# A change to a kernel

A Trainium2 kernel in Tile for eight cores. Each change is traced through the code before it is run; then its result is given, and at the end why.

## The inputs

From the reference program:

~~~python
kernel_name = 'mk_seq_postln_d1_jaxref_r8_d7400a'
~~~

The reference program's inputs, by name, type and shape, before any split over the cores:

~~~text
L0_attn_x: bfloat16 [4, 512, 128]
L0_attn_qkv_w: bfloat16 [384, 128]
L0_attn_qkv_b: bfloat16 [384]
L0_attn_fc_w: bfloat16 [128, 128]
L0_attn_fc_b: bfloat16 [128]
L0_ffn_w1_w: bfloat16 [512, 128]
L0_ffn_w1_s: bfloat16 [512]
L0_ffn_w2_w: bfloat16 [512, 128]
L0_ffn_w2_s: bfloat16 [512]
L0_ffn_h1_w: bfloat16 [512, 512]
L0_ffn_h1_s: bfloat16 [512]
L0_ffn_h2_w: bfloat16 [512, 512]
L0_ffn_h2_s: bfloat16 [512]
L0_ffn_w3_w: bfloat16 [128, 512]
L0_ffn_w3_s: bfloat16 [128]
~~~

## The kernel

This version passes the check below.

~~~python
import contextlib
import math
import concourse.bass as bass
import concourse.tile as tile
from concourse import mybir
from concourse.libnrt import ArmIdentity
from concourse.kernels.custom_comms.operand import get_peer_info
AF = mybir.ActivationFunctionType
OP = mybir.AluOpType
AX = mybir.AxisListType
ENG = mybir.EngineType
F32 = mybir.dt.float32
BF = mybir.dt.bfloat16
SCALE = 8 ** -0.5
EPS = 1e-5
SHIFT = 70.0 / SCALE
ARMS = 128
def input_shard_spec():
    return {"L0_attn_x": (("core_a", "core_b"), None, None)}
def _rank_addr(arm, r):
    want = arm.logical - arm.logical % 8 + r
    for k in range(ARMS):
        a = ArmIdentity(k, n=ARMS)
        if a.logical == want and a.pa.rid == arm.pa.rid:
            return a.pa
    raise ValueError(want)
def kernel(tc, ins, outs):
    nc = tc.nc
    out = outs[0]
    with tc.sbuf_pool(name="cst", bufs=1) as cst, tc.sbuf_pool(name="wrk", bufs=2) as wrk, \
            tc.sbuf_pool(name="pp", bufs=3) as pp, \
            tc.psum_pool(name="ps", bufs=2) as ps:
        order = {ENG.PE, ENG.Activation, ENG.DVE, ENG.Pool, ENG.SP}
        k = _Kernel(tc, nc, ins, cst, wrk, ps, pp)
        with tc.manual_schedule(engines=order):
            k.start()
        with contextlib.ExitStack() as spool:
            k.pss = spool.enter_context(tc.psum_pool(name="pss", bufs=2))
            with tc.manual_schedule(engines=order):
                k.front()
            with tc.manual_schedule(engines={ENG.Activation}):
                k.attend()
                spool.close()
                nc.gpsimd.memset(k.every[:], 0.0)
                with tc.collective(replica_groups=[list(range(8))], shared_outs=[k.every[:]], sems=1) as cc, \
                        tc.psum_pool(name="pst", bufs=4, reuse_waits="tile") as k.pst:
                    k.cc = cc
                    k.tail()
        o2 = out[:, :, :].rearrange("b (r p t) e -> p (b r) t e", r=2, p=128)
        nc.sync.dma_start(out=o2, in_=k.every[:])
class _Kernel:
    def __init__(self, tc, nc, ins, cst, wrk, ps, pp):
        self.tc, self.nc, self.ins, self.cst, self.wrk, self.ps, self.pp = tc, nc, ins, cst, wrk, ps, pp
    def c(self, shape, name, dt=BF):
        return self.cst.tile(shape, dt, name=name)
    def ld(self, eng, shape, name, src):
        t = self.c(shape, name)
        eng.dma_start(out=t[:], in_=src)
        return t
    def start(self):
        nc, ins, g, v = self.nc, self.ins, self.nc.gpsimd, self.nc.vector
        self.hb = nc.tensor.partition_id() % 2
        x = ins["L0_attn_x"]
        self.xk = self.ld(nc.sync, [128, 2, 2, 128], "xk", x[0, :, :].rearrange("(h p t) d -> p h t d", h=2, p=128))
        self.wn = self.ld(nc.scalar, [128, 3, 128], "wn", ins["L0_attn_qkv_w"][:, :].rearrange("(c p) d -> p c d", p=128))
        nc.scalar.preload_act_table_set("natural_log_exp_and_others")
        col = lambda n: ins[n].rearrange("(p o) -> p o", p=128)
        wv4 = lambda n: ins[n][:, :].rearrange("(p c) d -> p c d", c=4)
        self.brow0 = self.ld(nc.sync, [1, 384], "brow0", ins["L0_attn_qkv_b"].rearrange("(o e) -> o e", o=1))
        self.wsrc, self.ssrc = {}, {}
        for n, full in (("1", "w1"), ("2", "w2"), ("h1", "h1"), ("h2", "h2")):
            wide = 512 if n[0] == "h" else 128
            self.ssrc[n] = self.ld(nc.sync, [128, 4], "s" + n, col(f"L0_ffn_{full}_s"))
            self.wsrc[n] = self.ld(nc.sync, [128, 4, wide], "n" + n, wv4(f"L0_ffn_{full}_w"))
        self.ssrc["3"] = self.ld(nc.sync, [128, 1], "s3", col("L0_ffn_w3_s"))
        self.wsrc["3"] = self.ld(nc.sync, [128, 512], "n3", ins["L0_ffn_w3_w"][:, :])
        self.vb = self.c([128, 1], "vb")
        nc.sync.dma_start(out=self.vb[:], in_=ins["L0_attn_qkv_b"].rearrange("(h s j) -> h j s", s=3, j=8)[:, :, 2])
        self.fcw = self.ld(nc.sync, [128, 128], "fcw", ins["L0_attn_fc_w"][:, :])
        self.fcb = self.ld(nc.sync, [128, 1], "fcb", col("L0_attn_fc_b"))
        self.zz = self.c([128, 512], "zz")
        v.memset(self.zz[:], 0.0)
        self.wTp = self.c([128, 2, 8, 32], "wTp")
        v.memset(self.wTp[:], 0.0)
        self.bpad = self.c([1, 8, 32], "bpad")
        v.memset(self.bpad[:], 0.0)
        v.memset(self.bpad[:, :, 16:18], -SHIFT)
        self.one1 = self.c([1, 256], "one1")
        v.memset(self.one1[:], 1.0)
        self.every = self.c([128, 8, 2, 128], "every")
        self.mine = self.c([128, 2, 128], "mine")
        self.ident = ident = self.c([128, 128], "ident")
        g.memset(ident[:], 0.0)
        hm = self.c([128, 4, 2], "hm", F32)
        g.memset(hm[:], 1.0)
        spr = self.c([128, 4, 2], "spr", F32)
        g.memset(spr[:], 0.0)
        self.selN = self.c([128, 4, 32], "selN")
        g.memset(self.selN[:], 0.0)
        g.affine_select(out=ident[:], in_=ident[:], compare_op=OP.not_equal, fill=1.0, base=0,
                        pattern=[[-1, 128]], channel_multiplier=1)
        g.affine_select(out=hm[:], in_=hm[:], compare_op=OP.is_ge, fill=0.0, base=0,
                        pattern=[[-32, 4], [-8, 2]], channel_multiplier=1)
        g.affine_select(out=hm[:], in_=hm[:], compare_op=OP.is_ge, fill=0.0, base=7,
                        pattern=[[32, 4], [8, 2]], channel_multiplier=-1)
        g.affine_select(out=spr[:], in_=spr[:], compare_op=OP.not_equal, fill=1.0, base=-16,
                        pattern=[[-32, 4], [-1, 2]], channel_multiplier=1)
        g.tensor_copy(self.selN[:, :, 16:18], hm[:])
        self.tiny = self.c([128, 1], "tiny", F32)
        g.memset(self.tiny[:], 1e-30)
        self.eps = self.c([128, 1], "eps", F32)
        g.memset(self.eps[:], EPS)
        self.nhalf = self.c([128, 1], "nhalf", F32)
        g.memset(self.nhalf[:], -0.5)
        self.vaug = self.c([128, 4, 16, 9], "vaug")
        g.memset(self.vaug[:, :, :, 8:9], 1.0)
        self.onesd = self.c([128, 128], "onesd")
        g.memset(self.onesd[:], 1.0 / 128)
        hs = self.c([128, 4, 2], "hs", F32)
        v.tensor_tensor(hs[:], hm[:], spr[:], op=OP.add)
        self.mk = self.c([128, 2, 2], "mk", F32)
        v.tensor_reduce(out=self.mk[:].rearrange("p i j -> p (i j)"),
                        in_=hs[:].rearrange("p (r i) j -> p (i j) r", r=2), axis=AX.X, op=OP.add)
        self.kneg = self.c([128, 1], "kneg", F32)
        v.tensor_reduce(out=self.kneg[:], in_=spr[:].rearrange("p g j -> p (g j)"), axis=AX.X, op=OP.add, negate=True)
        self.rb = self.c([128, 1], "rb", F32)
        v.tensor_scalar(self.rb[:], self.kneg[:], 1.0, -200.0, op0=OP.add, op1=OP.mult)
    def dummy(self, k, n=256):
        for _ in range(k):
            self.nc.tensor.matmul(self.dm[:, 0:n], lhsT=self.zz[:, 0:128], rhs=self.zz[:, 0:n], start=True, stop=True)
    def front(self):
        nc, ps, wrk, v, a, pe = self.nc, self.ps, self.wrk, self.nc.vector, self.nc.scalar, self.nc.tensor
        ident, wTp, vaug = self.ident, self.wTp, self.vaug
        self.sp, self.pt, self.o, self.x1T, self.ab, self.on, self.y, self.oT = {}, {}, {}, {}, {}, {}, {}, {}
        self.dm = ps.tile([128, 512], F32, name="dm", tag="o")
        pe.matmul(self.dm[:, 0:256], lhsT=self.zz[:, 0:128], rhs=self.zz[:, bass.ds(self.hb * 256, 256)], start=True, stop=True)
        self.dummy(3)
        xp = ps.tile([128, 512], BF, name="xp", tag="m")
        for i in range(4):
            pe.transpose(xp[:, i * 128:(i + 1) * 128], self.xk[:, i // 2, i % 2, :], ident[:])
        self.xT = xT = self.c([128, 512], "xT")
        v.tensor_copy(xT[:], xp[:])
        wp = ps.tile([128, 384], BF, name="wp", tag="m")
        for i in range(3):
            pe.transpose(wp[:, i * 128:(i + 1) * 128], self.wn[:, i, :], ident[:])
        wpv = wp[:].rearrange("d (h a s j) -> d s h a j", a=2, s=3, j=8)
        v.tensor_copy(wTp[:, 1, :, 0:16].rearrange("d h (a j) -> d h a j", a=2), wpv[:, 1])
        a.copy(wTp[:, 0, :, 0:16].rearrange("d h (a j) -> d h a j", a=2), wpv[:, 0])
        v.tensor_copy(self.bpad[:, :, 0:16].rearrange("o h (a j) -> o h a j", a=2),
                      self.brow0[:].rearrange("o (h a s j) -> o s h a j", a=2, s=3, j=8)[:, 0])
        self.dummy(1)
        wTv = self.c([128, 128], "wTv")
        a.copy(wTv[:].rearrange("d (h j) -> d h j", j=8), wp[:].rearrange("d (h s j) -> d s h j", s=3, j=8)[:, 2])
        kT = self.kT = [self.c([128, 512], f"kT{i}") for i in range(2)]
        qm = self.qm = [[self.c([128, 2, 2, 128], f"qm{i}{t}") for t in range(2)] for i in range(2)]
        selN = self.selN[:].rearrange("p g r -> p (g r)")
        def projk(i, dst):
            pe.matmul(dst, lhsT=wTp[:, 1, 4 * i:4 * i + 4].rearrange("d g r -> d (g r)"), rhs=xT[:], start=True, stop=True)
        def projq(i, dst):
            pe.matmul(dst, lhsT=self.bpad[:, 4 * i:4 * i + 4].rearrange("o g r -> o (g r)"), rhs=self.one1[:], start=True, stop=False)
            pe.matmul(dst, lhsT=wTp[:, 0, 4 * i:4 * i + 4].rearrange("d g r -> d (g r)"),
                      rhs=xT[:, bass.ds(self.hb * 256, 256)], start=False, stop=True)
        def qfin(i, t, src, ct):
            xq = wrk.tile([128, 128], BF, name=f"xq{i}{t}", tag="xq")
            v.tensor_tensor(xq[:], src, ct, op=OP.add)
            for gi in range(2):
                for j in range(2):
                    v.tensor_scalar(qm[i][t][:, gi, j], xq[:], self.mk[:, gi, j:j + 1], None, op0=OP.mult)
        qsq = [self.c([128, 256], f"qsq{i}") for i in range(2)]
        ksq = [self.c([128, 512], f"ksq{i}") for i in range(2)]
        k2 = [self.c([128, 1], f"k2{i}", F32) for i in range(2)]
        kp0 = self.pss.tile([128, 2, 512], F32, name="kp0", tag="s")
        qp0 = ps.tile([128, 256], F32, name="qp0", tag="o")
        projk(0, kp0[:, 0])
        projq(0, qp0[:])
        a.activation(ksq[0][:], kp0[:, 0], AF.Square)
        a.activation(qsq[0][:], qp0[:], AF.Square)
        v.tensor_scalar(kT[0][:], kp0[:, 0], self.kneg[:], None, op0=OP.add)
        kn = ps.tile([128, 512], F32, name="kn0", tag="m")
        pe.matmul(kn[:], lhsT=selN, rhs=ksq[0][:], start=True, stop=True)
        qn0 = ps.tile([128, 256], F32, name="qn0", tag="m")
        pe.matmul(qn0[:], lhsT=selN, rhs=qsq[0][:], start=True, stop=True)
        v.tensor_reduce(out=k2[0][:], in_=kn[:], axis=AX.X, op=OP.max)
        lq = self.c([128, 128], "lq", F32)
        a.activation(lq[:], qn0[:, 0:128], AF.Ln, bias=self.tiny[:], scale=k2[0][:])
        ct = self.c([128, 128], "ct")
        a.activation(ct[:], lq[:], AF.Exp, bias=self.rb[:], scale=0.5)
        self.dummy(9)
        vp = self.pss.tile([128, 2, 512], F32, name="vp", tag="s")
        for kt in range(4):
            pe.matmul(vp[:, 0, kt * 128:(kt + 1) * 128], lhsT=xT[:, kt * 128:(kt + 1) * 128], rhs=wTv[:], start=True, stop=True)
        self.dummy(6)
        qfin(0, 0, qp0[:, 0:128], ct[:])
        self.consts2()
        self.S(0)
        self.dummy(1)
        self.S(1)
        v.tensor_copy(vaug[:, :, :, 0:8], vp[:, 0].rearrange("p (k h j) -> p k h j", k=4, j=8))
        qk = self.c([128, 128], "qk", F32)
        v.tensor_scalar(qk[:], qn0[:, 128:256], k2[0][:], 1e-30, op0=OP.mult, op1=OP.add)
        self.attend = lambda: self._attend(locals_)
        locals_ = dict(qk=qk, k2=k2, qsq=qsq, ksq=ksq, kT=kT, projk=projk, projq=projq, qfin=qfin, qp0=qp0, selN=selN)
    def _attend(self, d):
        nc, ps, wrk, v, a, pe = self.nc, self.ps, self.wrk, self.nc.vector, self.nc.scalar, self.nc.tensor
        qk, k2, qsq, ksq, kT, projk, projq, qfin, qp0, selN = (d[n] for n in "qk k2 qsq ksq kT projk projq qfin qp0 selN".split())
        cr = self.c([128, 128], "cr")
        qk1 = self.c([128, 256], "qk1", F32)
        cr1 = self.c([128, 256], "cr1")
        def guard_t1_ln():
            a.activation(qk[:], qk[:], AF.Ln)
        def guard_t1_act():
            a.activation(cr[:], qk[:], AF.Exp, bias=self.rb[:], scale=0.5)
        def k1():
            self.kp1 = ps.tile([128, 512], F32, name="kp1", tag="m")
            projk(1, self.kp1[:])
            v.tensor_scalar(kT[1][:], self.kp1[:], self.kneg[:], None, op0=OP.add)
            v.tensor_tensor(ksq[1][:], kT[1][:], kT[1][:], op=OP.mult)
        def qf01():
            qfin(0, 1, qp0[:, 128:256], cr[:])
        def q1():
            self.qp1 = ps.tile([128, 256], F32, name="qp1", tag="m")
            projq(1, self.qp1[:])
            v.tensor_copy(self.qs1[:], self.qp1[:])
        self.qs1 = self.c([128, 256], "qs1", F32)
        def q1_act():
            a.activation(qsq[1][:], self.qs1[:], AF.Square)
        def kn1():
            kn_ = ps.tile([128, 512], F32, name="kn1", tag="m")
            pe.matmul(kn_[:], lhsT=selN, rhs=ksq[1][:], start=True, stop=True)
            v.tensor_reduce(out=k2[1][:], in_=kn_[:], axis=AX.X, op=OP.max)
        def qn1():
            qn_ = ps.tile([128, 256], F32, name="qn1", tag="m")
            pe.matmul(qn_[:], lhsT=selN, rhs=qsq[1][:], start=True, stop=True)
            v.tensor_scalar(qk1[:], qn_[:], k2[1][:], 1e-30, op0=OP.mult, op1=OP.add)
        def guard_s1_ln():
            a.activation(qk1[:], qk1[:], AF.Ln)
        def guard_s1_act():
            a.activation(cr1[:], qk1[:], AF.Exp, bias=self.rb[:], scale=0.5)
        def qfin1():
            qfin(1, 0, self.qs1[:, 0:128], cr1[:, 0:128])
            qfin(1, 1, self.qs1[:, 128:256], cr1[:, 128:256])
        h = lambda n, c: (lambda: self.hprep(n, c))
        acts = {0: guard_t1_ln, 1: guard_t1_act, 2: q1_act, 4: guard_s1_ln, 5: guard_s1_act}
        fill = {
            0: [k1], 1: [qf01, q1, lambda: self.w12prep(0)], 2: [kn1, lambda: self.w12prep(1)], 3: [qn1, h("h1", 0)], 4: [h("h1", 1)],
            5: [qfin1, h("h1", 2)], 6: [h("h1", 3)], 7: [h("h2", 0)], 8: [h("h2", 1)], 9: [h("h2", 2)],
            10: [h("h2", 3)], 11: [self.fcprep, self.bprep, lambda: self.norm(0), lambda: self.ypre(0)],
            12: [lambda: self.fc(0), self.w3prep], 13: [lambda: self.ln1(0)], 14: [lambda: self.x1t(0)],
        }
        for n in range(16):
            self.EX(n)
            if n in acts:
                acts[n]()
            if n + 2 < 16:
                self.S(n + 2)
            self.AV(n)
            self.dummy_o(n, 2 if n < 5 else 1)
            for f in fill.get(n, []):
                f()
    def tail(self):
        a = self.nc.scalar
        a.preload_act_table_set("gelu_and_others")
        self.norm(1)
        self.ypre(1)
        self.l12(0)
        self.fc(1)
        g0 = self.glu(0)
        self.ln1(1)
        p0 = self.hl(0, "h1", g0)
        self.x1t(1)
        self.l12(1)
        r0 = self.gelu(0, "h1", p0)
        g1 = self.glu(1)
        p0 = self.hl(0, "h2", r0)
        r0 = self.gelu(0, "h2", p0)
        p1 = self.hl(1, "h1", g1)
        f0 = self.fin(0, r0)
        r1 = self.gelu(1, "h1", p1)
        self.ln2(0, f0)
        p1 = self.hl(1, "h2", r1)
        r1 = self.gelu(1, "h2", p1)
        f1 = self.fin(1, r1)
        self.ln2(1, f1)
        self.send()
    def consts2(self):
        g, s = self.nc.gpsimd, self
        s.cen = s.c([128, 128], "cen")
        g.tensor_scalar(s.cen[:], s.ident[:], 1.0 / 128, None, op0=OP.subtract)
        s.cen2 = s.c([128, 128], "cen2")
        g.tensor_scalar(s.cen2[:], s.cen[:], 2.0, None, op0=OP.mult)
        s.wt, s.ws = {}, {}
        for n, cs, extra in (("1", 4, 1.0), ("2", 4, 0.5), ("h1", 4, 1.0), ("h2", 4, 1.0), ("3", 1, 1.0)):
            f = s.c([128, cs], f"sf{n}", F32)
            g.tensor_copy(f[:], s.ssrc[n][:])
            src = s.wsrc[n]
            w = s.ws[n] = s.c(list(src.shape), f"ws{n}")
            for k in range(cs):
                sl = (slice(None), k) if cs > 1 else (slice(None),)
                g.tensor_scalar(w[sl], src[sl], f[:, k:k + 1], extra, op0=OP.mult, op1=OP.mult)
    chunks = [(t, st, gp, kp) for st in range(2) for t in range(2) for gp in range(2) for kp in range(2)]
    def S(self, n):
        t, st, gi, kp = self.chunks[n]
        sp = self.sp[n] = self.pss.tile([128, 2, 2, 2, 128], F32, name=f"s{n}", tag="s")
        for kk in range(2):
            for b in range(2):
                r = 64 * b
                k0 = (2 * kp + kk) * 128
                self.nc.tensor.matmul(sp[:, b, kk], lhsT=self.kT[st][r:r + 64, k0:k0 + 128],
                                      rhs=self.qm[st][t][r:r + 64, gi], start=True, stop=True)
    def EX(self, n):
        self.pt[n] = self.pp.tile([128, 2, 2, 2, 128], BF, name=f"p{n}", tag="p")
        self.nc.scalar.activation(self.pt[n][:], self.sp[n][:], AF.Exp, scale=SCALE)
    def AV(self, n):
        t, st, gi, kp = self.chunks[n]
        if t not in self.o:
            self.o[t] = self.ps.tile([128, 512], F32, name=f"o{t}", tag="o")
        ov = self.o[t][:, 0:144].rearrange("p (h j) -> p h j", j=9)
        for kk in range(2):
            for b in range(2):
                for j in range(2):
                    h = 8 * st + 2 * (2 * b + gi) + j
                    kt = 2 * kp + kk
                    self.nc.tensor.matmul(ov[:, h], lhsT=self.pt[n][:, b, kk, j], rhs=self.vaug[:, kt, h],
                                          start=(kt == 0 and h == 0), stop=(kt == 3), skip_group_check=True)
    def dummy_o(self, n, k=1):
        t = self.chunks[n][0]
        for _ in range(k):
            self.nc.tensor.matmul(self.o[t][:, 144:512], lhsT=self.zz[:, 0:128], rhs=self.zz[:, 0:368],
                                  start=False, stop=False, skip_group_check=True)
    def fcprep(self):
        nc, ps = self.nc, self.ps
        fp = ps.tile([128, 128], F32, name="fp", tag="m")
        nc.tensor.matmul(fp[:], lhsT=self.fcw[:], rhs=self.cen[:], start=True, stop=True)
        fcT = self.wt["fc"] = self.c([128, 128], "fcT")
        nc.vector.tensor_copy(fcT[:], fp[:])
    def bprep(self):
        nc, ps = self.nc, self.ps
        bp = ps.tile([1, 128], F32, name="bp", tag="m")
        nc.tensor.matmul(bp[:], lhsT=self.vb[:], rhs=self.wt["fc"][:], start=True, stop=False)
        nc.tensor.matmul(bp[:], lhsT=self.fcb[:], rhs=self.cen[:], start=False, stop=True)
        self.brow = self.c([1, 128], "brow")
        nc.vector.tensor_copy(self.brow[:], bp[:])
    def w12prep(self, i):
        nc = self.nc
        if i == 0:
            self.p12 = self.ps.tile([128, 2, 4, 128], BF, name="p12", tag="m")
        for c in range(4):
            nc.tensor.transpose(self.p12[:, i, c], self.ws["12"[i]][:, c, :], self.ident[:])
        if i == 1:
            w = self.wt["12"] = self.c([128, 2, 4, 128], "T12")
            nc.vector.tensor_copy(w[:], self.p12[:])
    def hprep(self, name, c):
        nc = self.nc
        if c == 0:
            self.wt[name] = self.c([128, 4, 4, 128], f"T{name}")
        if c % 2 == 0:
            self.ph = self.ps.tile([128, 4, 2, 128], BF, name=f"p{name}{c}", tag="m")
        sv = self.ws[name][:, c, :].rearrange("o (i k) -> o k i", k=4)
        for k in range(4):
            nc.tensor.transpose(self.ph[:, k, c % 2], sv[:, k], self.ident[:])
        if c % 2 == 1:
            nc.vector.tensor_copy(self.wt[name][:, :, c - 1:c + 1, :], self.ph[:])
    def w3prep(self):
        nc = self.nc
        p = self.ps.tile([128, 4, 128], F32, name="p3", tag="m")
        sv = self.ws["3"][:].rearrange("o (i k) -> o k i", k=4)
        for k in range(4):
            nc.tensor.matmul(p[:, k], lhsT=sv[:, k], rhs=self.cen[:], start=True, stop=True)
        w = self.wt["3"] = self.c([128, 4, 128], "T3")
        nc.vector.tensor_copy(w[:], p[:])
    def norm(self, t):
        nc, wrk, ps = self.nc, self.wrk, self.ps
        ov = self.o[t][:, 0:144].rearrange("p (h j) -> p h j", j=9)
        rc = wrk.tile([128, 16, 1], F32, name=f"rc{t}", tag="rc")
        nc.vector.reciprocal(rc[:], ov[:, :, 8:9])
        on = wrk.tile([128, 16, 8], BF, name=f"on{t}", tag="on")
        nc.vector.tensor_tensor(on[:], ov[:, :, 0:8], rc[:].to_broadcast([128, 16, 8]), op=OP.mult)
        self.on[t] = on
    def ypre(self, t):
        nc, ps = self.nc, self.ps
        y = self.y[t] = ps.tile([128, 129], F32, name=f"y{t}", tag="m")
        nc.vector.memset(y[:, 128:129], (128 * EPS) ** 0.5)
        nc.tensor.matmul(y[:, 0:128], lhsT=self.xT[:, bass.ds(self.hb * 256 + t * 128, 128)], rhs=self.cen2[:], start=True, stop=False)
        nc.tensor.matmul(y[:, 0:128], lhsT=self.one1[:, 0:128], rhs=self.brow[:], start=False, stop=False)
    def fc(self, t):
        nc, wrk, ps = self.nc, self.wrk, self.ps
        tp = ps.tile([128, 128], BF, name=f"tp{t}", tag="m")
        nc.tensor.transpose(tp[:], self.on[t][:].rearrange("p h j -> p (h j)"), self.ident[:])
        oT = wrk.tile([128, 128], BF, name=f"oT{t}", tag="oT")
        nc.vector.tensor_copy(oT[:], tp[:])
        nc.tensor.matmul(self.y[t][:, 0:128], lhsT=oT[:], rhs=self.wt["fc"][:], start=False, stop=True)
    def rstd(self, t, y, nm):
        nc, wrk = self.nc, self.wrk
        j2 = wrk.tile([128, 129], BF, name=f"j{nm}{t}", tag="j2")
        ss = wrk.tile([128, 1], F32, name=f"ss{nm}{t}", tag="ss")
        nc.scalar.activation(j2[:], y[:], AF.Square, scale=128 ** -0.5, accum_out=ss[:])
        rs = wrk.tile([128, 1], F32, name=f"rs{nm}{t}", tag="rs")
        nc.gpsimd.tensor_tensor(rs[:], ss[:], self.nhalf[:], op=OP.pow)
        return rs
    def ln1(self, t):
        nc, wrk = self.nc, self.wrk
        if t == 0:
            st = wrk.tile([128, 6], F32, name="st", tag="st")
            nc.vector.bn_stats(st[:], self.y[t][:, 0:128])
            mv = wrk.tile([128, 2], F32, name="mv", tag="mv")
            nc.vector.bn_aggr(mv[:], st[:])
            nc.vector.tensor_scalar(mv[:, 1:2], mv[:, 1:2], EPS, None, op0=OP.add)
            rs = wrk.tile([128, 1], F32, name="rs0", tag="rs")
            nc.gpsimd.tensor_tensor(rs[:], mv[:, 1:2], self.nhalf[:], op=OP.pow)
        else:
            rs = self.rstd(t, self.y[t], "a")
        self.x1 = wrk.tile([128, 128], BF, name=f"x1{t}", tag="x1")
        nc.vector.tensor_scalar(self.x1[:], self.y[t][:, 0:128], rs[:], None, op0=OP.mult)
    def x1t(self, t):
        nc, wrk, ps = self.nc, self.wrk, self.ps
        tp = ps.tile([128, 128], BF, name=f"xtp{t}", tag="m")
        nc.tensor.transpose(tp[:], self.x1[:], self.ident[:])
        self.x1T[t] = wrk.tile([128, 128], BF, name=f"x1T{t}", tag="x1T")
        nc.vector.tensor_copy(self.x1T[t][:], tp[:])
    def l12(self, t):
        self.ab[t] = []
        for hf in range(2):
            ab = self.pst.tile([128, 2, 2, 128], F32, name=f"ab{t}{hf}", tag="t")
            for i in range(2):
                for c in range(2):
                    self.nc.tensor.matmul(ab[:, i, c], lhsT=self.wt["12"][:, i, 2 * hf + c], rhs=self.x1T[t][:],
                                          start=True, stop=True)
            self.ab[t].append(ab)
    def glu(self, t):
        nc, wrk = self.nc, self.wrk
        gts = []
        for hf in range(2):
            ab = self.ab[t][hf]
            th = wrk.tile([128, 2, 128], F32, name=f"th{t}{hf}", tag=f"th{hf}")
            u = wrk.tile([128, 2, 128], F32, name=f"u{t}{hf}", tag=f"u{hf}")
            gt = wrk.tile([128, 2, 128], BF, name=f"g{t}{hf}", tag=f"g{hf}")
            nc.scalar.activation(th[:], ab[:, 0], AF.Tanh, scale=0.5)
            nc.vector.scalar_tensor_tensor(out=u[:], in0=th[:], scalar=1.0, in1=ab[:, 0], op0=OP.add, op1=OP.mult)
            nc.vector.tensor_tensor(gt[:], u[:], ab[:, 1], op=OP.mult)
            gts.append(gt)
        return gts
    def hl(self, t, name, src):
        ps = [self.pst.tile([128, 2, 128], F32, name=f"h{name}{t}{hf}", tag="t") for hf in range(2)]
        for ks, hf in (((0, 1), 0), ((0, 1), 1), ((2, 3), 0), ((2, 3), 1)):
            for k in ks:
                for c in range(2):
                    self.nc.tensor.matmul(ps[hf][:, c], lhsT=self.wt[name][:, k, 2 * hf + c],
                                          rhs=src[k // 2][:, k % 2], start=(k == 0 and c == 0),
                                          stop=(k == 3), skip_group_check=True)
        return ps
    def gelu(self, t, name, p):
        rs = []
        for hf in range(2):
            r = self.wrk.tile([128, 2, 128], BF, name=f"r{name}{t}{hf}", tag=f"r{name}{hf}")
            self.nc.scalar.activation(r[:], p[hf][:], AF.Gelu)
            rs.append(r)
        return rs
    def fin(self, t, src):
        nc = self.nc
        f = self.ps.tile([128, 129], F32, name=f"f{t}", tag="o")
        nc.vector.memset(f[:, 128:129], (128 * EPS) ** 0.5)
        nc.tensor.matmul(f[:, 0:128], lhsT=self.x1T[t][:], rhs=self.cen[:], start=True, stop=False)
        for k in range(4):
            nc.tensor.matmul(f[:, 0:128], lhsT=src[k // 2][:, k % 2], rhs=self.wt["3"][:, k], start=False, stop=(k == 3))
        return f
    def ln2(self, t, f):
        nc, wrk = self.nc, self.wrk
        rs = self.rstd(t, f, "b")
        nc.vector.tensor_scalar(self.mine[:, t], f[:, 0:128], rs[:], None, op0=OP.mult)
    def send(self):
        tc, cc, every, mine = self.tc, self.cc, self.every, self.mine
        for arm in tc.SwitchCoreId([ENG.Pool, ENG.DVE], n=ARMS):
            r = arm.logical % 8
            if r != 0:
                pi = get_peer_info(arm.pa, _rank_addr(arm, 0))
                cc.remote_dma(every[:, r], mine[:], remote_sem=cc.sems[0], pid=pi.peer_pid,
                              routing_id=pi.peer_routing_id, dma_engine_mask=pi.peer_dma_mask)
            else:
                tot = sum(bin(get_peer_info(_rank_addr(arm, k), arm.pa).peer_dma_mask).count("1") for k in range(1, 8))
                cc.wait_entry_barrier(synchronizes=[every[:]])
                self.nc.vector.tensor_copy(every[:, 0], mine[:])
                cc.wait_inc(cc.sems[0], tot, acquire=[every[:]])
~~~

## The check

Each version is built for the chip and then run in the instruction-level simulator with its race detector on. The run must end, and the outputs must be finite and agree with the reference within bounds. A version can fail by a data race, a semaphore race, a deadlock, NaN or inf, wrong values, a read of memory that it has not written, or a refusal by the build. The simulator fills memory that was never written with NaN and refuses most reads of bytes that still belong to an earlier tile. Tile gives a tile its slot at its first write; tiles of one tag take their slots in the order in which the code first writes them, while other ready work may be reordered; a deadlock over slots is found when the kernel is built.

## Change 1, to the kernel above

~~~diff
--- before.py
+++ after.py
@@ -15,6 +15,8 @@
 EPS = 1e-5
 SHIFT = 70.0 / SCALE
 ARMS = 128
+GROW = math.log(1.02)
+L_MIN = 1e-34
 def input_shard_spec():
     return {"L0_attn_x": (("core_a", "core_b"), None, None)}
 def _rank_addr(arm, r):
@@ -41,7 +43,7 @@
             with tc.manual_schedule(engines={ENG.Activation}):
                 k.attend()
                 spool.close()
-                nc.gpsimd.memset(k.every[:], 0.0)
+                k.clear()
                 with tc.collective(replica_groups=[list(range(8))], shared_outs=[k.every[:]], sems=1) as cc, \
                         tc.psum_pool(name="pst", bufs=4, reuse_waits="tile") as k.pst:
                     k.cc = cc
@@ -91,7 +93,7 @@
         self.mine = self.c([128, 2, 128], "mine")
         self.ident = ident = self.c([128, 128], "ident")
         g.memset(ident[:], 0.0)
-        hm = self.c([128, 4, 2], "hm", F32)
+        hm = self.hm = self.c([128, 4, 2], "hm", F32)
         g.memset(hm[:], 1.0)
         spr = self.c([128, 4, 2], "spr", F32)
         g.memset(spr[:], 0.0)
@@ -110,12 +112,12 @@
         g.memset(self.tiny[:], 1e-30)
         self.eps = self.c([128, 1], "eps", F32)
         g.memset(self.eps[:], EPS)
+        self.onesc = self.c([128, 1], "onesc")
+        g.memset(self.onesc[:], 1.0)
         self.nhalf = self.c([128, 1], "nhalf", F32)
         g.memset(self.nhalf[:], -0.5)
         self.vaug = self.c([128, 4, 16, 9], "vaug")
         g.memset(self.vaug[:, :, :, 8:9], 1.0)
-        self.onesd = self.c([128, 128], "onesd")
-        g.memset(self.onesd[:], 1.0 / 128)
         hs = self.c([128, 4, 2], "hs", F32)
         v.tensor_tensor(hs[:], hm[:], spr[:], op=OP.add)
         self.mk = self.c([128, 2, 2], "mk", F32)
@@ -124,7 +126,7 @@
         self.kneg = self.c([128, 1], "kneg", F32)
         v.tensor_reduce(out=self.kneg[:], in_=spr[:].rearrange("p g j -> p (g j)"), axis=AX.X, op=OP.add, negate=True)
         self.rb = self.c([128, 1], "rb", F32)
-        v.tensor_scalar(self.rb[:], self.kneg[:], 1.0, -200.0, op0=OP.add, op1=OP.mult)
+        v.tensor_scalar(self.rb[:], self.kneg[:], 1.0 - GROW / 200, -200.0, op0=OP.add, op1=OP.mult)
     def dummy(self, k, n=256):
         for _ in range(k):
             self.nc.tensor.matmul(self.dm[:, 0:n], lhsT=self.zz[:, 0:128], rhs=self.zz[:, 0:n], start=True, stop=True)
@@ -264,6 +266,7 @@
         self.ypre(1)
         self.l12(0)
         self.fc(1)
+        self.flag()
         g0 = self.glu(0)
         self.ln1(1)
         p0 = self.hl(0, "h1", g0)
@@ -281,7 +284,85 @@
         r1 = self.gelu(1, "h2", p1)
         f1 = self.fin(1, r1)
         self.ln2(1, f1)
+        self.redo()
         self.send()
+    def clear(self):
+        e = self.every[:].rearrange("p r t d -> p (r t d)")
+        self.nc.gpsimd.tensor_scalar(e[:, 0:512], self.ws["3"][:], 0.0, None, op0=OP.mult)
+        for w in range(1, 4):
+            self.nc.gpsimd.tensor_copy(e[:, 512 * w:512 * w + 512], e[:, 0:512])
+    def flag(self):
+        nc, wrk, ps = self.nc, self.wrk, self.ps
+        lm = wrk.tile([128, 2], F32, name="lm", tag="lm")
+        for t in range(2):
+            ov = self.o[t][:, 0:144].rearrange("p (h j) -> p h j", j=9)
+            nc.vector.tensor_reduce(out=lm[:, t:t + 1], in_=ov[:, :, 8], axis=AX.X, op=OP.min)
+        ok = wrk.tile([128, 2], BF, name="ok", tag="ok")
+        nc.vector.tensor_scalar(ok[:], lm[:], L_MIN, None, op0=OP.is_ge)
+        cp = ps.tile([1, 2], F32, name="cp", tag="m")
+        nc.tensor.matmul(cp[:], lhsT=self.onesc[:], rhs=ok[:], start=True, stop=True)
+        self.cnt = wrk.tile([1, 2], mybir.dt.int32, name="cnt", tag="cnt")
+        nc.vector.tensor_copy(self.cnt[:], cp[:])
+    def redo(self):
+        tc, nc, wrk = self.tc, self.nc, self.wrk
+        engines = [ENG.PE, ENG.Activation, ENG.DVE]
+        n0, n1 = (nc.values_load(self.cnt[0:1, t:t + 1], engines=engines, min_val=0, max_val=128) for t in range(2))
+        with tc.If(n0 + n1 < 256):
+            for t in range(2):
+                self.exact(t)
+                self.norm(t)
+                self.ypre(t)
+                self.fc(t)
+                self.lnx(t, self.y[t], "a")
+                self.x1 = wrk.tile([128, 128], BF, name=f"xx1{t}", tag="x1")
+                nc.vector.tensor_scalar(self.x1[:], self.y[t][:, 0:128], self.rx[:], None, op0=OP.mult)
+                self.x1t(t)
+                self.l12(t)
+                r = self.gelu(t, "h1", self.hl(t, "h1", self.glu(t)))
+                r = self.gelu(t, "h2", self.hl(t, "h2", r))
+                f = self.fin(t, r)
+                self.lnx(t, f, "b")
+                nc.vector.tensor_scalar(self.mine[:, t], f[:, 0:128], self.rx[:], None, op0=OP.mult)
+    def lnx(self, t, y, nm):
+        nc, wrk = self.nc, self.wrk
+        j2 = wrk.tile([128, 129], BF, name=f"xj{nm}{t}", tag="j2")
+        self.rx = wrk.tile([128, 1], F32, name=f"rx{nm}{t}", tag="rs")
+        nc.scalar.activation(j2[:], y[:], AF.Square, scale=128 ** -0.5, accum_out=self.rx[:])
+        nc.scalar.activation(self.rx[:], self.rx[:], AF.Ln)
+        nc.scalar.activation(self.rx[:], self.rx[:], AF.Exp, scale=-0.5)
+    def exact(self, t):
+        nc, wrk, pe, v = self.nc, self.wrk, self.nc.tensor, self.nc.vector
+        o = self.o[t] = self.ps.tile([128, 512], F32, name=f"xo{t}", tag="o")
+        ov = o[:, 0:144].rearrange("p (h j) -> p h j", j=9)
+        for st in range(2):
+            qp = self.ps.tile([128, 128], F32, name=f"xqp{t}{st}", tag="m")
+            pe.matmul(qp[:], lhsT=self.bpad[:, 4 * st:4 * st + 4].rearrange("o g r -> o (g r)"),
+                      rhs=self.one1[:, 0:128], start=True, stop=False)
+            pe.matmul(qp[:], lhsT=self.wTp[:, 0, 4 * st:4 * st + 4].rearrange("d g r -> d (g r)"),
+                      rhs=self.xT[:, bass.ds(self.hb * 256 + t * 128, 128)], start=False, stop=True)
+            qs = wrk.tile([128, 128], BF, name=f"xqs{t}{st}", tag="xqs")
+            v.tensor_scalar(qs[:], qp[:], SCALE, None, op0=OP.mult)
+            qh = wrk.tile([128, 8, 128], BF, name=f"xqh{t}{st}", tag="xqh")
+            v.tensor_tensor(qh[:], qs[:].unsqueeze(1).to_broadcast([128, 8, 128]),
+                            self.hm[:].rearrange("p g j -> p (g j)").unsqueeze(2).to_broadcast([128, 8, 128]), op=OP.mult)
+            for i in range(0, 8, 2):
+                nm = wrk.tile([128, 2], F32, name=f"xm{t}{st}{i}", tag="xm")
+                p = wrk.tile([128, 2, 512], BF, name=f"xp{t}{st}{i}", tag="xp")
+                tp = self.pst.tile([128, 2, 4, 128], BF, name=f"xt{t}{st}{i}", tag="t")
+                pT = wrk.tile([128, 2, 4, 128], BF, name=f"xpT{t}{st}{i}", tag="xpT")
+                for j in range(2):
+                    s = self.pst.tile([128, 512], F32, name=f"xs{t}{st}{i}{j}", tag="t")
+                    pe.matmul(s[:], lhsT=qh[:, i + j], rhs=self.kT[st][:], start=True, stop=True)
+                    v.tensor_reduce(out=nm[:, j:j + 1], in_=s[:], axis=AX.X, op=OP.max, negate=True)
+                    nc.scalar.activation(p[:, j], s[:], AF.Exp, bias=nm[:, j:j + 1])
+                    for k in range(4):
+                        pe.transpose(tp[:, j, k], p[:, j, 128 * k:128 * k + 128], self.ident[:])
+                v.tensor_copy(pT[:], tp[:])
+                for j in range(2):
+                    h = 8 * st + i + j
+                    for k in range(4):
+                        pe.matmul(ov[:, h], lhsT=pT[:, j, k], rhs=self.vaug[:, k, h], start=(k == 0 and h == 0),
+                                  stop=(k == 3), skip_group_check=True)
     def consts2(self):
         g, s = self.nc.gpsimd, self
         s.cen = s.c([128, 128], "cen")
~~~

### Trace

1. The diff, hunk by hunk.
- New constants `GROW` and `L_MIN`.
- The Pool memset of `every` becomes `k.clear()`.
- `hm` is also stored as `self.hm`.
- `onesc`, a bf16 [128,1] tile of ones, is added and `onesd` is removed.
- `rb` uses `1.0 - GROW / 200`.
- `flag()` goes into `tail` after `fc(1)`. It uses wrk tags lm, ok, cnt and PSUM tag "m".
- `redo()` goes in before `send()`, with `values_load` and `tc.If`.
- `lnx` uses tags j2 and rs. `exact` uses PSUM tags o, m, t and wrk tags xqs, xqh, xm, xp, xpT.

2. `rb`. Rows with `kneg` = -1 had (−1+1)·−200 = 0 and now get about (−0.000099)·−200 = 0.0198 = ln 1.02. Other rows stay near −200. Rounding of 0.999901 in fp32 is about 6e-8 against 9.9e-5, which is harmless. The correction `ct` grows by 2 %, so every score of a query and head shifts down by the same amount. `norm` divides that common factor out. The exponent stays below about 70, so no overflow is introduced.

3. `onesd` removed: is it read anywhere? `front`, `_attend`, `fcprep`, `fin` and `rstd` use `cen`, `cen2`, `zz`, `nhalf`. No line reads `onesd`. `onesc` is filled by `g.memset(self.onesc[:], 1.0)` before any read.

4. `clear`. `every` is 8·2·128 = 2048 bf16 per partition. `ws["3"]` is [128,512], written in `consts2` from `wsrc["3"]`. The first instruction writes 0:512 as finite weights times 0.0, and w = 1, 2, 3 copy to 512:1024, 1024:1536 and 1536:2048. All 2048 are covered, and the trips are disjoint from their source. A Pool read after a Pool write across cores needs a wait by the Trainium skill's GPSIMD page. Here each core reads its own 16 partitions, and Tile tracks the dependency besides. The writes stand before `tc.collective`, as the memset did, so the entry barrier still follows them.

5. `flag` reads. `ov[:, :, 8]` is the [128,16] column of sums in `o[0]` and `o[1]`, at elements 9h+8, the last being 143. Every one is written by `AV`. Was `o[0]` given up already? Tag "o" has two slots: dm, qp0, o0, o1 in order. The next tile is f0 in `fin(0)`, after `flag` in the code. Both reads come before it, so o0 is live. One PSUM input per VectorE instruction, which is allowed.

6. Tag "m" with two slots around `flag`. y1 takes a slot in `ypre(1)`, tp1 takes the other in `fc(1)` and is freed by the `oT` copy. cp then takes that slot, and is freed by the copy into `cnt`. `x1t(1)` takes it next, while y1 is freed by `ln1(1)`. The chain cp ← ok ← lm ← o needs no tile written later. No cycle, also with ACT held in program order, since `flag` has no ACT work.

7. The count. lhsT [128,1] and rhs [128,2], both bf16, give cp [1,2] with at most 128, exact in fp32 and in int32. `min_val=0, max_val=128` fits.

8. `redo`. Registers are loaded on PE, Activation and DVE. Does any instruction in the block run elsewhere? `norm`: vector. `ypre`, `fc`, `x1t`, `l12`, `hl`, `fin`: PE and vector. `glu`, `gelu`, `lnx`: scalar and vector. `exact`: PE, vector and scalar. `rstd`, which uses Pool, is replaced by `lnx`. So the three engines suffice. `self.hb` is a PE value used on PE only.

9. `exact` layout. `kT[st]` rows are 32g+8j+(0..7) plus rows 16 and 17 of each group at −1. `hm` is 1 only on the eight rows of (g, j), so rows 16 and 17 of `qs`, about −70, are multiplied by 0. Index i+j for i = 0, 2, 4, 6 is 2g+j, and `h = 8 * st + i + j` matches `8 * st + 2 * (2 * b + gi) + j`. First trip: h = 0; middle (st 0, i 4, j 1): h = 5; last: h = 15. Scores are [query, 512 keys], 2048 B, one bank. `bias=nm` is the negated max, so exponents are at most 0 and the sum is at least about 1.

10. `exact` accumulation. `start=(k == 0 and h == 0)` clears the bank's bits once. Later heads find clear bits and overwrite, then add for k = 1..3, as the Trainium skill's PSUM page gives for groups sharing a bank on disjoint columns. The transposes land in `tp`, a different bank (2·4·128·2 B = 2048 B), so their bit clearing does not touch `xo`. The output runs are even and aligned.

11. Slots in `exact`: tag "t", four slots. First writes run xs(j0), xt, xs(j1). xt is held until `v.tensor_copy(pT[:], tp[:])`, and each xs is freed by its exp. At most four are wanted and none waits on a later one. Then `l12` takes two and `hl` two more; the second `hl` takes the ab slots, which `glu` has freed. Tag "o" runs xo0, f0, xo1, f1; `norm` frees xo. Tag "m": xqp, then y with tp and xtp beside it. PSUM is 2+2+4 = 8 banks, since pss is closed.

12. `lnx`. `accum_out` writes `rx`, Ln and Exp rewrite it on the same engine, and Tile adds the waits. y[:] covers 129 columns; column 128 comes from the memset in `ypre` or `fin`. Its square over 128 is EPS, so exp(−0.5·ln) is the right rstd. Ln, Exp, Tanh and Gelu need table switches; the Trainium skill's ScalarE page says a back-end pass places a load where an activation needs one.

13. `mine` is written by `ln2` and conditionally again by DVE in the block. `send` follows, and its remote read on Pool and copy on DVE depend on both. Is the untaken branch safe? Then `mine` keeps the `ln2` values, fully written. New wrk space: xqh, xp and xpT at 2 KiB × 2 each, a small growth.

14. `qh` multiplies a [128,8,128] broadcast of bf16 `qs` by a broadcast of fp32 `hm`. Both start at partition 0 in SBUF, so no quadrant mismatch arises. Mixed dtypes already occur in `qfin`. The shapes agree.

15. Weighing. No certain fault was found. The riskiest access is the late read of `o[0]` in `flag`, closed by `fin(0)` writing the next "o" tile only afterwards. The remaining doubt is whether the builder takes `tc.If` within the collective and the ACT-ordered schedule; no printed line speaks against it. A pass is expected.

Verdict before the run: it passes the check (chance of passing: 76 in 100).

### Result

The version passed the check.

## Why change 1 passed

A near version read memory that it had not written, or went out of bounds:

~~~text
concourse.bass_interp.WorkerFailure: Worker process crashed during simulation: 7 (exit code 1)
Worker 7 raised RuntimeError: Attempt to read data for sbuf tensor every_152 (id: 26) accessed memory that's uninitialized
~~~

From that version to this one (the hunks that bear on the fault; 5 others are left out):

~~~diff
--- before.py
+++ after.py
@@ -42,4 +44,5 @@
                 k.attend()
                 spool.close()
+                k.clear()
                 with tc.collective(replica_groups=[list(range(8))], shared_outs=[k.every[:]], sems=1) as cc, \
                         tc.psum_pool(name="pst", bufs=4, reuse_waits="tile") as k.pst:
@@ -281,5 +285,83 @@
         f1 = self.fin(1, r1)
         self.ln2(1, f1)
+        self.redo()
         self.send()
+    def clear(self):
+        e = self.every[:].rearrange("p r t d -> p (r t d)")
+        self.nc.gpsimd.tensor_scalar(e[:, 0:512], self.ws["3"][:], 0.0, None, op0=OP.mult)
+        for w in range(1, 4):
+            self.nc.gpsimd.tensor_copy(e[:, 512 * w:512 * w + 512], e[:, 0:512])
+    def flag(self):
+        nc, wrk, ps = self.nc, self.wrk, self.ps
+        lm = wrk.tile([128, 2], F32, name="lm", tag="lm")
+        for t in range(2):
+            ov = self.o[t][:, 0:144].rearrange("p (h j) -> p h j", j=9)
+            nc.vector.tensor_reduce(out=lm[:, t:t + 1], in_=ov[:, :, 8], axis=AX.X, op=OP.min)
+        ok = wrk.tile([128, 2], BF, name="ok", tag="ok")
+        nc.vector.tensor_scalar(ok[:], lm[:], L_MIN, None, op0=OP.is_ge)
+        cp = ps.tile([1, 2], F32, name="cp", tag="m")
+        nc.tensor.matmul(cp[:], lhsT=self.onesc[:], rhs=ok[:], start=True, stop=True)
+        self.cnt = wrk.tile([1, 2], mybir.dt.int32, name="cnt", tag="cnt")
+        nc.vector.tensor_copy(self.cnt[:], cp[:])
+    def redo(self):
+        tc, nc, wrk = self.tc, self.nc, self.wrk
+        engines = [ENG.PE, ENG.Activation, ENG.DVE]
+        n0, n1 = (nc.values_load(self.cnt[0:1, t:t + 1], engines=engines, min_val=0, max_val=128) for t in range(2))
+        with tc.If(n0 + n1 < 256):
+            for t in range(2):
+                self.exact(t)
+                self.norm(t)
+                self.ypre(t)
+                self.fc(t)
+                self.lnx(t, self.y[t], "a")
+                self.x1 = wrk.tile([128, 128], BF, name=f"xx1{t}", tag="x1")
+                nc.vector.tensor_scalar(self.x1[:], self.y[t][:, 0:128], self.rx[:], None, op0=OP.mult)
+                self.x1t(t)
+                self.l12(t)
+                r = self.gelu(t, "h1", self.hl(t, "h1", self.glu(t)))
+                r = self.gelu(t, "h2", self.hl(t, "h2", r))
+                f = self.fin(t, r)
+                self.lnx(t, f, "b")
+                nc.vector.tensor_scalar(self.mine[:, t], f[:, 0:128], self.rx[:], None, op0=OP.mult)
+    def lnx(self, t, y, nm):
+        nc, wrk = self.nc, self.wrk
+        j2 = wrk.tile([128, 129], BF, name=f"xj{nm}{t}", tag="j2")
+        self.rx = wrk.tile([128, 1], F32, name=f"rx{nm}{t}", tag="rs")
+        nc.scalar.activation(j2[:], y[:], AF.Square, scale=128 ** -0.5, accum_out=self.rx[:])
+        nc.scalar.activation(self.rx[:], self.rx[:], AF.Ln)
+        nc.scalar.activation(self.rx[:], self.rx[:], AF.Exp, scale=-0.5)
+    def exact(self, t):
+        nc, wrk, pe, v = self.nc, self.wrk, self.nc.tensor, self.nc.vector
+        o = self.o[t] = self.ps.tile([128, 512], F32, name=f"xo{t}", tag="o")
+        ov = o[:, 0:144].rearrange("p (h j) -> p h j", j=9)
+        for st in range(2):
+            qp = self.ps.tile([128, 128], F32, name=f"xqp{t}{st}", tag="m")
+            pe.matmul(qp[:], lhsT=self.bpad[:, 4 * st:4 * st + 4].rearrange("o g r -> o (g r)"),
+                      rhs=self.one1[:, 0:128], start=True, stop=False)
+            pe.matmul(qp[:], lhsT=self.wTp[:, 0, 4 * st:4 * st + 4].rearrange("d g r -> d (g r)"),
+                      rhs=self.xT[:, bass.ds(self.hb * 256 + t * 128, 128)], start=False, stop=True)
+            qs = wrk.tile([128, 128], BF, name=f"xqs{t}{st}", tag="xqs")
+            v.tensor_scalar(qs[:], qp[:], SCALE, None, op0=OP.mult)
+            qh = wrk.tile([128, 8, 128], BF, name=f"xqh{t}{st}", tag="xqh")
+            v.tensor_tensor(qh[:], qs[:].unsqueeze(1).to_broadcast([128, 8, 128]),
+                            self.hm[:].rearrange("p g j -> p (g j)").unsqueeze(2).to_broadcast([128, 8, 128]), op=OP.mult)
+            for i in range(0, 8, 2):
+                nm = wrk.tile([128, 2], F32, name=f"xm{t}{st}{i}", tag="xm")
+                p = wrk.tile([128, 2, 512], BF, name=f"xp{t}{st}{i}", tag="xp")
+                tp = self.pst.tile([128, 2, 4, 128], BF, name=f"xt{t}{st}{i}", tag="t")
+                pT = wrk.tile([128, 2, 4, 128], BF, name=f"xpT{t}{st}{i}", tag="xpT")
+                for j in range(2):
+                    s = self.pst.tile([128, 512], F32, name=f"xs{t}{st}{i}{j}", tag="t")
+                    pe.matmul(s[:], lhsT=qh[:, i + j], rhs=self.kT[st][:], start=True, stop=True)
+                    v.tensor_reduce(out=nm[:, j:j + 1], in_=s[:], axis=AX.X, op=OP.max, negate=True)
+                    nc.scalar.activation(p[:, j], s[:], AF.Exp, bias=nm[:, j:j + 1])
+                    for k in range(4):
+                        pe.transpose(tp[:, j, k], p[:, j, 128 * k:128 * k + 128], self.ident[:])
+                v.tensor_copy(pT[:], tp[:])
+                for j in range(2):
+                    h = 8 * st + i + j
+                    for k in range(4):
+                        pe.matmul(ov[:, h], lhsT=pT[:, j, k], rhs=self.vaug[:, k, h], start=(k == 0 and h == 0),
+                                  stop=(k == 3), skip_group_check=True)
     def consts2(self):
         g, s = self.nc.gpsimd, self
~~~

The place most at risk is the output buffer on the cores that receive nothing. In `send`, rank 0 alone gets the peers' pieces and runs `tensor_copy(every[:, 0], mine[:])`. The other seven ranks only send. Yet every core ends with `nc.sync.dma_start(out=o2, in_=k.every[:])`, which reads all of `every`. The rule, from the check, is that such a read needs bytes written earlier on that core.

The old memset is gone, and `clear` takes its place. It writes columns 0:512 from `ws["3"]` times 0.0, then copies them to 512:1024, 1024:1536 and 1536:2048, which is 8·2·128 = 2048 elements per partition. `ws["3"]` is filled in `consts2`, earlier in the program, and its weights are finite, so the product is zero and not NaN.

The near version has neither the memset nor `k.clear()`. Worker 7 stopped on a read of `every_152` as uninitialized. The message does not name the instruction; the reader is likely that final DMA, since a sending rank never writes `every`. Adding the call and the method removes the fault. The near version also lacks `flag`, `redo` and `exact`, but none of them touches `every`.

The trace in hindsight. Step 4 decided it: it counts 2048 elements and shows four disjoint pieces covering them, with a finite source. It does not say who reads `every` on ranks 1 to 7, and step 15 ranks the read of `o[0]` above it; the near run shows the clear was the line that mattered.



The result settles step 15's doubt: the builder takes `tc.If` inside the collective and under the Activation schedule. It also settles that the slot orders of steps 6 and 11 build. Whether the simulated inputs entered the `redo` branch is not shown, so steps 9 and 10 rest on the code alone. Step 12 leans on a back-end pass for table loads; its effect on a chip is not run.

To carry over. When a change replaces the memset of a buffer that only one rank fills but every rank stores, check that the replacement writes every element on the sending ranks before the final store, and that anything multiplied by zero is finite.
